# A change to a kernel

A Trainium2 kernel in raw Bass. Each change is traced through the code before it is run; then its result is given, and at the end why.

## The inputs

The reference program's inputs, by name, type and shape:

~~~text
x: float32 [2, 2048, 512]
cond_1024: float32 [2, 512]
L0_cond_attention_weights: float32 [512, 16]
L0_cond_temperature: float32 [1, 1, 16]
L0_cond_values: float32 [512, 16, 64]
L0_cond_operator: float32 [1024, 512]
L0_cond_ff1: float32 [1024, 512]
L0_cond_ff1_bias: float32 [1, 1, 512]
L0_cond_ff2: float32 [512, 512]
L0_cond_ff2_bias: float32 [1, 1, 512]
L0_cond_ln_gamma: float32 [512]
L0_cond_ln_beta: float32 [512]
L1_cond_w_ada: float32 [512, 3072]
L1_cond_b_ada: float32 [3072]
L1_cond_w_qkv: float32 [512, 1536]
L1_cond_b_qkv: float32 [1536]
L1_cond_w_out: float32 [512, 512]
L1_cond_b_out: float32 [512]
L1_cond_rel_table: float32 [32, 16]
L1_cond_w_mlp1: float32 [512, 2048]
L1_cond_b_mlp1: float32 [2048]
L1_cond_w_mlp2: float32 [2048, 512]
L1_cond_b_mlp2: float32 [512]
~~~

## The kernel

This version passes the check below. Parts that the changes do not touch are left out, as marked.

~~~python
import concourse.bass as bass
from concourse import mybir
from contextlib import ExitStack
FP32 = mybir.dt.float32
F32R = mybir.dt.float32r
ALU = mybir.AluOpType
ACT = mybir.ActivationFunctionType
AX = mybir.AxisListType
B, S, D = 2, 2048, 512
T = B * S
P = 128
KD = D // P
CH = 512
NCH = S // CH
TT = CH // P
# ... lines 16 to 18 left out
H1, HD = 16, 32
F1 = 4 * D
FB = F1 // P
NB = 32
QB = S // P
# ... lines 24 to 27 left out
START = 1
EPS_ATT, EPS_LN1, EPS_LN2 = 1e-30, 1e-6, 1e-6
SCALE = 1.0 / float(HD) ** 0.5
def f32(ap):
    return ap.bitcast(FP32)
# ... lines 33 to 45 left out
def relative_bias_and_ratio(nc, g):
    ctx = ExitStack()
    with ctx:
        def sb(name, shape, dt=FP32):
            return ctx.enter_context(nc.sbuf_tensor(name, shape, dt))
        def sem(name):
            return semaphore(nc, g, name)
        table = sb("table", [NB, H1])
        onehot = sb("onehot", [NB, 512])
        steps = sb("steps", [32, S])
# ... lines 56 to 63 left out
        dcol = sb("dcol", [32, 4, H1])
        dhi = sb("dhi", [32, H1], F32R)
        krows = sb("krows", [32, 2, S], F32R)
# ... lines 67 to 71 left out
        ps = ctx.enter_context(nc.psum_tensor("ps0", [P, 8, 512], FP32))
        table_in = sem("table_in")
        small_in = sem("small_in")
# ... lines 75 to 86 left out
        d_step = sem("d_step")
        krow_done = sem("krow_done")
        krow_out = [sem(f"krow_out{i}") for i in range(2)]
# ... lines 90 to 96 left out
        block = ctx.enter_context(nc.Block())
        skew = bass.AP(g["bias_rows"].tensor, P - 1, [[512 - 1, P], [P * 512, H1], [1, BAND]])
        @block.sync
        def _(sp):
# ... lines 101 to 103 left out
            sp.dma_start(w_att[:, :, :], g["w_att"].rearrange("(k p) h -> p k h", p=P)).then_inc(small_in, 16)
            sp.dma_start(steps[:, :], g["steps"]).then_inc(small_in, 16)
            sp.dma_start(masks[:, :], g["masks"]).then_inc(small_in, 16)
            sp.dma_start(counts[:, :], g["counts"].partition_broadcast(48)).then_inc(small_in, 16)
            for b in range(B):
                sp.dma_start(temp[32 * b:32 * b + H0, :], g["temp"]).then_inc(small_in, 16)
            sp.dma_start(temp[H0:32, :], g["temp"]).then_inc(small_in, 16)
# ... lines 111 to 113 left out
            for h in range(H1):
                sp.wait_ge(row_copied, h + 1 + START)
                sp.dma_start(g["bias_rows"][h], rows[:, h % 4, :]).then_inc(row_out[h % 4], 16)
            for n in range(2, B * NCH):
                sp.wait_ge(att_mm, n - 1 + START)
                b, c = n // NCH, n % NCH
# ... lines 120 to 131 stand in the diff
                sp.wait_ge(tr_copied, h + 1 + START)
                sp.dma_start(g["band_t"][h], band_t[:, h % 4, :]).then_inc(bt_out[h % 4], 16)
# ... lines 134 to 139 left out
            for i in range(4):
                sp.wait_ge(bt_out[i], 16 * (H1 // 4) + START)
            for i in range(2):
                sp.wait_ge(krow_out[i], 16 * (H1 // 2) + START)
        @block.tensor
        def _(pe):
            pe.wait_ge(table_in, 48 + START)
            pe.matmul(ps[:, 0, 0:H1], onehot[:, 0:1].to_broadcast([NB, P]), table[:, :], start=True, stop=True)
            pe.matmul(ps[:, 1, 0:H1], onehot[:, 510:511].to_broadcast([NB, P]), table[:, :],
                      start=True, stop=True).then_inc(far_mm, 1)
            for h in range(H1):
# ... lines 151 to 154 left out
            pe.wait_ge(small_in, 16 * 7 + START)
# ... lines 156 to 165 left out
            for h in range(H1):
# ... lines 167 to 173 left out
        def _(act):
            for h in range(H1):
                act.wait_ge(row_mm, h + 1 + START)
                if h >= 4:
                    act.wait_ge(row_out[h % 4], 16 * (h // 4) + START)
                act.activation(rows[:, h % 4, :], ps[:, 2 + h % 2, :], ACT.Copy).then_inc(row_copied, 1)
            act.wait_ge(att_zero, 1 + START)
            for n in range(B * NCH):
                b, c = n // NCH, n % NCH
                act.wait_ge(att_mm, n + 1 + START)
                act.activation(att[32 * b:32 * b + H0, c * CH:(c + 1) * CH], ps[32 * b:32 * b + H0, 4 + n % 2, :],
                               ACT.Copy).then_inc(att_copied, 1)
            act.wait_ge(r_step, 2 + START)
            act.activation(att[:, :], ratio[:, :], ACT.Exp).then_inc(e_done, 1)
            for h in range(H1):
                act.wait_ge(tr_mm, h + 1 + START)
                if h >= 4:
                    act.wait_ge(bt_out[h % 4], 16 * (h // 4) + START)
                act.activation(band_t[:, h % 4, :], ps[:, 6 + h % 2, 0:BAND], ACT.Copy).then_inc(tr_copied, 1)
        @block.vector
        def _(dve):
            dve.memset(att[:, :], 0.0).then_inc(att_zero, 1)
            dve.wait_ge(far_mm, 1 + START)
            for i in range(2):
                dve.tensor_copy(far[:, i, :], ps[:, i, 0:H1]).then_inc(far_done, 1)
            dve.wait_ge(far_done, 2 + START)
            dve.wait_ge(small_in, 16 * 7 + START)
            dve.tensor_tensor(dcol[:, 0, :], far[0:32, 1, :], far[0:32, 0, :], ALU.subtract).then_inc(d_step, 1)
            dve.wait_ge(d_step, 1 + START)
            dve.tensor_copy(dhi[:, :], dcol[:, 0, :]).then_inc(d_step, 1)
            dve.wait_ge(d_step, 2 + START)
            dve.tensor_tensor(dcol[:, 1, :], dcol[:, 0, :], f32(dhi[:, :]), ALU.subtract).then_inc(d_step, 1)
            dve.tensor_scalar(dcol[:, 2, :], f32(dhi[:, :]), masks[:, 0:1], masks[:, 2:3],
                              ALU.mult, ALU.add).then_inc(d_step, 1)
            dve.wait_ge(d_step, 4 + START)
# ... lines 209 to 214 stand in the diff
            dve.tensor_scalar(ratio[:, :], att[:, :], amax[:, :], temp[:, :], ALU.subtract, ALU.mult).then_inc(r_step, 1)
            dve.wait_ge(e_done, 1 + START)
            dve.tensor_tensor(den[:, :], att[:, :], counts[:, :], ALU.mult).then_inc(r_step, 1)
# ... lines 218 to 222 left out
            dve.tensor_tensor(ratio[:, :], att[:, :], counts[:, :], ALU.mult).then_inc(r_step, 1)
            dve.wait_ge(band_in, 16 + START)
            for i, (lo, hi) in enumerate(((0, 2 * P), (2 * P, BAND))):
# ... lines 226 to 239 stand in the diff
        def sb(name, shape, dt=FP32):
            return ctx.enter_context(nc.sbuf_tensor(name, shape, dt))
        def sem(name):
            return semaphore(nc, g, name)
        NS = 3
        stage = sb("stage", [P, NS, 2048])
# ... lines 246 to 253 left out
        gates = sb("gates", [P, 2, B, D])
        ps = ctx.enter_context(nc.psum_tensor("ps1", [P, 8, 512], FP32))
        cond_in = sem("cond_in")
        small_in = sem("small_in1")
# ... lines 258 to 271 left out
        block = ctx.enter_context(nc.Block())
        halves = lambda ap, k: ap[k * P:(k + 2) * P, :].rearrange("(k p) n -> p k n", p=P)
        four = lambda ap: ap.rearrange("(k p) n -> p k n", p=P)
        PIECES = [
# ... lines 276 to 283 left out
        NP = len(PIECES)
# ... lines 285 to 287 left out
        def _(sp):
            sp.dma_start(cond[:, :, :], g["cond_t"].rearrange("(k p) b -> p k b", p=P)).then_inc(cond_in, 16)
            for n in range(NP + 6):
                if n >= NS:
                    if n - NS < NP:
                        sp.wait_ge(lo_done, n - NS + 1 + START)
                    else:
                        sp.wait_ge(ada_mm, n - NS - NP + 1 + START)
                if n < NP:
                    src = PIECES[n][0]
                    dst = stage[:, n % NS, :].rearrange("p (k n) -> p k n", k=src.shape[1])
                else:
                    j = n - NP
                    src = four(g["w_ada"][:, j * D:(j + 1) * D])
                    dst = stage[:, n % NS, :].rearrange("p (k n) -> p k n", k=KD)
                sp.dma_start(dst, src).then_inc(stage_in[n % NS], 16)
                if n == 2:
                    sp.dma_start(ff1_bias[:, :], g["ff1_bias"]).then_inc(small_in, 16)
                    sp.dma_start(ada_cols[:, :, :], g["b_ada_cols"]).then_inc(small_in, 16)
                    for j, i in ROWS.items():
                        sp.dma_start(ada_rows[:, i, :], g["b_ada"][:, j * D:(j + 1) * D].partition_broadcast(P)
                                     ).then_inc(small_in, 16)
            sp.wait_ge(gate_done, 2 * B + START)
            sp.dma_start(g["gates"].rearrange("i b p n -> p i b n"), gates[:, :, :, :]).then_inc(gate_out, 16)
            sp.wait_ge(gate_out, 16 + START)
        @block.tensor
        def _(pe):
# ... lines 315 to 348 left out
        def _(act):
            act.wait_ge(cond_in, 16 + START)
            act.activation(silu[:, :, :], cond[:, :, :], ACT.Silu).then_inc(silu_done, 1)
            def piece(n):
                src, hi, _lo = PIECES[n]
                act.wait_ge(stage_in[n % NS], 16 * (n // NS + 1) + START)
                act.activation(hi, stage[:, n % NS, :].rearrange("p (k n) -> p k n", k=src.shape[1]),
                               ACT.Copy).then_inc(hi_done, 1)
            for n in range(3):
                piece(n)
            for m in range(MB):
                if m % 2 == 0:
                    piece(3 + m // 2)
                act.wait_ge(m_mm, m + 1 + START)
                act.activation(w["m_hi"][:, m, :], ps[:, 1 + m % 2, :], ACT.Copy).then_inc(m_hi_done, 1)
        @block.vector
        def _(dve):
# ... lines 366 to 368 left out
            dve.tensor_tensor(cond_lo[:, :, :], cond[:, :, :], f32(cond_hi[:, :, :]), ALU.subtract).then_inc(cond_split, 1)
            def piece(n):
                src, hi, lo = PIECES[n]
                dve.wait_ge(hi_done, n + 1 + START)
                dve.tensor_tensor(lo, stage[:, n % NS, :].rearrange("p (k n) -> p k n", k=src.shape[1]),
                                  f32(hi), ALU.subtract).then_inc(lo_done, 1)
            for n in range(3):
                piece(n)
            for m in range(MB):
# ... lines 378 to 380 left out
                dve.tensor_tensor(w["m_lo"][:, m, :], ps[:, 1 + m % 2, :], f32(w["m_hi"][:, m, :]),
                                  ALU.subtract).then_inc(m_lo_done, 1)
            dve.wait_ge(small_in, 16 * 4 + START)
# ... lines 384 to 398 left out
def first_layer(nc, g, w):
    ctx = ExitStack()
    with ctx:
        def sb(name, shape, dt=FP32):
            return ctx.enter_context(nc.sbuf_tensor(name, shape, dt))
        def sem(name):
            return semaphore(nc, g, name)
        NT = B * NCH
# ... lines 407 to 440 left out
        c_lo_done = sem("c_lo_done")
# ... lines 442 to 462 left out
        block = ctx.enter_context(nc.Block())
        @block.sync
        def _(sp):
# ... lines 466 to 476 left out
            def chunk(n, last):
                if not last:
                    sp.wait_ge(c_lo_done, n + 1 + START)
# ... lines 480 to 497 left out
            sp.dma_start(rows[:, 0, :], g["ln_gamma"].partition_broadcast(P)).then_inc(rows_in, 16)
            sp.dma_start(rows[:, 1, :], g["ln_beta"].partition_broadcast(P)).then_inc(rows_in, 16)
            sp.dma_start(rows[:, 2, :], g["ff2_bias"].partition_broadcast(P)).then_inc(rows_in, 16)
            sp.dma_start(keep[:, :], g["keep"].partition_broadcast(P)).then_inc(rows_in, 16)
# ... lines 502 to 510 left out
        def _(pe):
# ... lines 512 to 549 left out
        def _(act):
# ... lines 551 to 570 left out
        def _(dve):
# ... lines 572 to 639 left out
        def _(pool):
# ... lines 641 to 649 left out
            def chunk(n, last):
                for m in range(MB):
                    pool.wait_ge(attn_hi_done, n * MB + (m + 1) + START)
                    pool.tensor_tensor(a_lo[:, m % 3, :], attn[:, m % 2, :], f32(a_hi[:, m % 3, :]),
                                       ALU.subtract).then_inc(attn_lo_done, 1)
                    if m == 3:
                        residual(n)
                for f in range(KD):
                    pool.wait_ge(r_hi_done, n * KD + (f + 1) + START)
                    pool.tensor_tensor(r_lo[:, f, :], relu[:, f % 2, :], f32(r_hi[:, f, :]),
                                       ALU.subtract).then_inc(r_lo_done, 1)
                if not last:
                    prepare(n + 1)
                for t in range(TT):
                    pool.wait_ge(norm_done, n * TT + (t + 1) + START)
                    pool.tensor_tensor(z[:, t, :], z[:, t, :], rows[:, 0, :], ALU.mult).then_inc(gamma_done, 1)
# ... lines 666 to 670 left out
def project_qkv(nc, g):
    ctx = ExitStack()
    with ctx:
        def sb(name, shape, dt=FP32):
            return ctx.enter_context(nc.sbuf_tensor(name, shape, dt))
        def sem(name):
            return semaphore(nc, g, name)
        NT = B * NCH
# ... lines 679 to 681 left out
        stage = sb("stage3", [P, 2, 3 * D])
        xn = sb("xn3", [P, 2, TT, D])
# ... lines 684 to 695 left out
        small_in = sem("small_in3")
        w_in = [sem(f"w_in{i}") for i in range(2)]
        w_hi_done = sem("w_hi_done")
        w_lo_done = sem("w_lo_done")
# ... lines 700 to 719 left out
        block = ctx.enter_context(nc.Block())
        @block.sync
        def _(sp):
# ... lines 723 to 727 left out
            def chunk(n, s, last):
                if not last:
                    sp.wait_ge(tr_mm, n * KD + START)
                    sp.wait_ge(rope_done, n * 2 + START)
                    load(n + 1, 1 - s)
                for i, j in enumerate(ORDER):
                    hi, lo = (g["q_hi"], g["q_lo"]) if j < KD else (g["k_hi"], g["k_lo"])
                    r = j % KD * P
                    sp.wait_ge(qk_lo_done, n * NQK + (i + 1) + START)
                    for src, dst in ((qk_hi, hi), (qk_lo, lo)):
                        sp.dma_start(dst[bass.ds(n // NCH, 1), r:r + P, bass.ds((n % NCH) * CH, CH)]
                                     .rearrange("o p s -> p (o s)"),
                                     f32(src[:, i % 4, :])).then_inc(qk_out[i % 4], 16)
                for t in range(TT):
                    sp.wait_ge(v_done, n * TT + (t + 1) + START)
                    sp.dma_start(g["v_rows"][bass.ds(n * CH + t * P, P), :], vo[:, t % 2, :]).then_inc(v_out[t % 2], 16)
# ... lines 744 to 762 left out
        def _(pe):
# ... lines 764 to 801 left out
        def _(act):
# ... lines 803 to 810 left out
            def chunk(n, s, last):
                for i, j in enumerate(ORDER):
                    act.wait_ge(qk_mm, n * NQK + (i + 1) + START)
                    act.wait_ge(qk_lo_done, n * NQK + max(i - 3, 0) + START)
                    act.activation(qk[:, i % 4, :], ring[:, i % 2, :], ACT.Identity, bias=b_qk[:, j:j + 1],
                                   scale=SCALE if j < KD else 1.0).then_inc(qk_done, 1)
                if not last:
                    modulate(n + 1, 1 - s)
# ... lines 819 to 829 left out
        def _(dve):
# ... lines 831 to 870 left out
        def _(pool):
            def split_h(n, s):
                for k in range(KD):
                    pool.wait_ge(h_hi_done, n * KD + (k + 1) + START)
                    pool.tensor_tensor(h_lo[:, s, k, :], h[:, k % 2, :], f32(h_hi[:, s, k, :]),
                                       ALU.subtract).then_inc(h_lo_done, 1)
            def chunk(n, s, last):
                for i, j in enumerate(ORDER):
                    pool.wait_ge(qk_hi_done, n * NQK + (i + 1) + START)
                    pool.tensor_tensor(qk_lo[:, i % 4, :], qk[:, i % 4, :], f32(qk_hi[:, i % 4, :]),
                                       ALU.subtract).then_inc(qk_lo_done, 1)
                if not last:
                    split_h(n + 1, 1 - s)
            split_h(0, 0)
            with pool.Fori(0, NT // 2 - 1) as i:
                for s in range(2):
                    chunk(i * 2 + s, s, False)
            chunk(NT - 2, 0, False)
            chunk(NT - 1, 1, True)
def attention(nc, g):
    ctx = ExitStack()
    with ctx:
        def sb(name, shape, dt=FP32):
            return ctx.enter_context(nc.sbuf_tensor(name, shape, dt))
        def sem(name):
            return semaphore(nc, g, name)
# ... lines 897 to 947 left out
        block = ctx.enter_context(nc.Block())
        def segment(t):
            qc, kt = t // QB, t % QB
            lo, hi = max(kt - 1, 4 * qc), min(kt + 1, 4 * qc + 3)
# ... lines 952 to 964 left out
        def _(sp):
            def load(n, u):
# ... lines 967 to 969 left out
                for dst, i, src in parts:
                    sp.dma_start(f32(dst[HD * i:HD * i + HD, u, :, :]), rows(src)).then_inc(qk_in[u], 16)
# ... lines 972 to 980 left out
            def maxima(n, u):
                sp.wait_ge(mt_done, n * 2 + 2 + START)
                for i, src in enumerate((m_hi, m_lo)):
                    row = f32(q[MROW + i:MROW + i + 1, u, :, :]).rearrange("o a (t i r) -> o i (a t) r", i=P // SQ, r=SQ)
                    for j in range(P // SQ):
                        sp.dma_start(row[:, j], f32(src[SQ * j:SQ * j + SQ, :])).then_inc(m_in, 16)
# ... lines 987 to 1013 left out
        def _(pe):
# ... lines 1015 to 1026 left out
            def product(n, u, t):
# ... lines 1028 to 1031 left out
                first, last = kt == 0, kt == QB - 1
# ... lines 1033 to 1062 left out
        def _(act):
            def take(n, qc):
# ... lines 1065 to 1067 left out
                act.activation(cx[:, qc, :], av(qc), ACT.Copy).then_inc(cx_done, 1)
# ... lines 1069 to 1088 left out
        def _(dve):
# ... lines 1090 to 1104 left out
            def maxima(n):
# ... lines 1106 to 1116 left out
                dve.tensor_tensor(m_lo[:, :], nt[:, :], f32(m_hi[:, :]), ALU.subtract).then_inc(mt_done, 1)
            def add_band(n, u, t, a):
                lo, hi = segment(t)
                qc, kt = t // QB, t % QB
                bank = st(u, t, a)[:, (lo - 4 * qc) * P:(hi + 1 - 4 * qc) * P]
                dve.wait_ge(st_mm, n * (2 * STEP) + (2 * t + a + 1) + START)
                dve.tensor_tensor(bank, bank, wt[:, u, a, (lo - kt + 1) * P:(hi - kt + 2) * P],
# ... lines 1124 to 1147 left out
                unit(1, 1, e)
            with dve.Fori(0, LOOPS) as i:
                for u in range(SETS):
# ... lines 1151 to 1157 stand in the diff
            return ctx.enter_context(nc.sbuf_tensor(name, shape, dt))
        def sem(name):
            return semaphore(nc, g, name)
        NT = B * NCH
# ... lines 1162 to 1164 left out
        sums = sb("sums5", [B * H1 * NCH, CH])
        c = sb("c5", [P, 2, KD, CH])
        inv = sb("inv5", [P, 2, KD, CH])
        c_hi, c_lo = sb("c5_hi", [P, 2, KD, CH], F32R), sb("c5_lo", [P, 2, KD, CH], F32R)
        b_out = sb("b_out5", [P, D])
# ... lines 1170 to 1175 stand in the diff
        small_in = sem("small_in5")
        sums_in = sem("sums_in")
        inv_done = sem("inv_done")
        inv_out = sem("inv_out")
        c_in = [sem(f"c_in5{i}") for i in range(2)]
# ... lines 1181 to 1186 stand in the diff
        c_lo_done = sem("c_lo_done5")
        xb_done = sem("xb_done")
# ... lines 1189 to 1193 left out
        block = ctx.enter_context(nc.Block())
        @block.sync
        def _(sp):
# ... lines 1197 to 1199 left out
            def load_context(n, s):
                sp.dma_start(c[:, s, :, :], g["ctx_t"][bass.ds(n // NCH, 1), :, bass.ds((n % NCH) * CH, CH)]
                             .rearrange("o (k p) s -> p (o k) s", p=P)).then_inc(c_in[s], 16)
            def load_inverse(n, s):
                for h in range(HB):
# ... lines 1205 to 1215 stand in the diff
                sp.dma_start(tiles(g["x1_tiles"], n), x1[:, s, :, :]).then_inc(x2_out[s], 16)
            sp.dma_start(sums[:, :], g["sums"].rearrange("h (c s) -> (h c) s", s=CH)).then_inc(sums_in, 16)
            sp.dma_start(w[:, :, :], g["w_out"].rearrange("(k p) n -> p k n", p=P)).then_inc(w_in, 16)
            load_context(0, 0)
            load_x1(0, 0)
            sp.dma_start(b_out[:, :], g["b_out"].partition_broadcast(P)).then_inc(small_in, 16)
            sp.dma_start(gate[:, :, :], g["gates"][0].rearrange("b p n -> p b n")).then_inc(small_in, 16)
            sp.wait_ge(inv_done, 1 + START)
# ... lines 1224 to 1234 stand in the diff
        def _(pe):
            def chunk(n, s):
                pe.wait_ge(c_lo_done, n + 1 + START)
                for t in range(TT):
                    pe.wait_ge(gated, n * TT + max(t - 3, 0) + START)
                    for k in range(KD):
                        mm = matmul3(pe, ps[:, (4 * s + t) % 8, :], c_hi[:, s, k, t * P:(t + 1) * P],
                                     c_lo[:, s, k, t * P:(t + 1) * P], w_hi[:, k, :], w_lo[:, k, :],
                                     k == 0, k == KD - 1)
                    mm.then_inc(o_mm, 1)
            pe.wait_ge(w_lo_done, 1 + START)
            with pe.Fori(0, NT // 2) as i:
                for s in range(2):
                    chunk(i * 2 + s, s)
        @block.scalar
        def _(act):
            def split(n, s):
                act.wait_ge(c_done, n + 1 + START)
# ... lines 1253 to 1265 stand in the diff
                dve.wait_ge(c_in[s], n // 2 * 80 + 80 + START)
                dve.tensor_tensor(c[:, s, :, :], c[:, s, :, :], inv[:, s, :, :], ALU.mult).then_inc(c_done, 1)
            def chunk(n, s, last):
                if not last:
                    divide(n + 1, 1 - s)
                for t in range(TT):
                    dve.wait_ge(o_mm, n * TT + (t + 1) + START)
                    dve.wait_ge(x2_done, n * TT + t + START)
                    dve.tensor_tensor(yg[:, :], ps[:, (4 * s + t) % 8, :],
                                      gate[:, bass.ds(n // NCH, 1), :].rearrange("p o d -> p (o d)"),
                                      ALU.mult).then_inc(gated, 1)
# ... lines 1277 to 1282 stand in the diff
            dve.tensor_tensor(w_lo[:, :, :], w[:, :, :], f32(w_hi[:, :, :]), ALU.subtract).then_inc(w_lo_done, 1)
            dve.wait_ge(small_in, 32 + START)
            for b in range(B):
# ... lines 1286 to 1294 stand in the diff
            def chunk(n, s):
                pool.wait_ge(c_hi_done, n + 1 + START)
                pool.tensor_tensor(c_lo[:, s, :, :], c[:, s, :, :], f32(c_hi[:, s, :, :]), ALU.subtract).then_inc(c_lo_done, 1)
                pool.wait_ge(x_in[s], n // 2 * 16 + 16 + START)
                for t in range(TT):
                    pool.tensor_tensor(x1[:, s, t, :], x1[:, s, t, :],
                                       gate_b[:, bass.ds(n // NCH, 1), :].rearrange("p o d -> p (o d)"),
                                       ALU.add).then_inc(xb_done, 1)
            pool.wait_ge(gate_b_done, B + START)
# ... lines 1304 to 1310 stand in the diff
            return ctx.enter_context(nc.sbuf_tensor(name, shape, dt))
# ... lines 1312 to 1318 stand in the diff
        h = sb("h6", [P, 2, CH])
        h_hi, h_lo = sb("h6_hi", [P, KD, CH], F32R), sb("h6_lo", [P, KD, CH], F32R)
# ... lines 1321 to 1323 left out
        b1 = sb("b16", [P, FB])
        b2 = sb("b26", [P, D])
        gate = sb("gate6", [P, B, D])
        stats = sb("stats6", [P, TT, 6])
        mv = sb("mv6", [P, TT, 2])
        std = sb("std6", [P, TT, 1])
        rstd = sb("rstd6", [P, TT, 1])
# ... lines 1331 to 1337 stand in the diff
        small_in = sem("small_in6")
        xn_in = sem("xn_in6")
# ... lines 1340 to 1357 left out
        gated = sem("gated6")
        sum_done = sem("sum_done")
# ... lines 1360 to 1371 stand in the diff
            def load(n):
                sp.wait_ge(tr_mm, n * KD + START)
                sp.dma_start(xn[:, :, :], tile(g["x1_tiles"], n)).then_inc(xn_in, 16)
            def chunk(n, last):
# ... lines 1376 to 1395 stand in the diff
        @block.tensor
        def _(pe):
            def transposes(n):
                pe.wait_ge(norm_done, n * TT + TT + START)
                for k in range(KD):
                    pe.wait_ge(h_done, n * KD + max(k - 1, 0) + START)
                    for t in range(TT):
                        mm = pe.transpose(tr[:, k % 2, t * P:(t + 1) * P], xn[:, t, k * P:(k + 1) * P], g["ident_sb"][:, :])
                    mm.then_inc(tr_mm, 1)
            def up(n, j):
                pe.wait_ge(gelu_done, n * FB + max(j - 1, 0) + START)
                for k in range(KD):
                    mm = matmul3(pe, ring[:, j % 2, :], w1_hi[:, k, j * P:(j + 1) * P], w1_lo[:, k, j * P:(j + 1) * P],
                                 h_hi[:, k, :], h_lo[:, k, :], k == 0, k == KD - 1)
# ... lines 1410 to 1415 stand in the diff
                    matmul3(pe, acc[:, t, :], u_hi[:, j % 3, t * P:(t + 1) * P], u_lo[:, j % 3, t * P:(t + 1) * P],
                            w2_hi[:, j, :], w2_lo[:, j, :], j == 0, j == FB - 1).then_inc(down_mm, 1)
            def chunk(n, last):
                pe.wait_ge(h_lo_done, n * KD + KD + START)
                for j in range(FB + 2):
                    if j < FB:
                        up(n, j)
                    if j == FB and not last:
                        transposes(n + 1)
# ... lines 1425 to 1431 stand in the diff
        def _(act):
            def modulate(n):
                for k in range(KD):
                    act.wait_ge(tr_mm, n * KD + (k + 1) + START)
                    act.wait_ge(h_lo_done, n * KD + max(k - 1, 0) + START)
# ... lines 1437 to 1447 stand in the diff
                    act.wait_ge(u_lo_done, n * FB + max(j - 1, 0) + START)
                    act.activation(u[:, j % 2, :], ring[:, j % 2, :], ACT.Gelu_apprx_tanh,
# ... lines 1450 to 1467 stand in the diff
                    dve.wait_ge(mv_done, n * TT + START)
                dve.bn_stats(stats[:, t, :], xn[:, t, :]).then_inc(st_done, 1)
# ... lines 1470 to 1478 left out
            def norm(n, t):
                dve.wait_ge(rstd_done, n + 1 + START)
                dve.tensor_scalar(xn[:, t, :], xn[:, t, :], mv[:, t, 0:1], rstd[:, t, :],
                                  ALU.subtract, ALU.mult).then_inc(norm_done, 1)
            def split_h(n):
                dve.wait_ge(up_mm, n * FB + START)
# ... lines 1485 to 1487 left out
            def chunk(n, last):
                for j in range(FB):
# ... lines 1490 to 1495 stand in the diff
                        statistics(n + 1, j - (FB // 2 - TT))
                    if j == FB // 2:
                        moments(n + 1)
                    if j == FB - TT - 1:
                        reciprocals(n + 1)
                    if j >= FB - TT:
                        norm(n + 1, j - (FB - TT))
                if not last:
                    split_h(n + 1)
                for t in range(TT):
                    dve.wait_ge(down_mm, n * (FB * TT) + ((FB - 1) * TT + t + 1) + START)
                    dve.tensor_tensor(y[:, t, :], acc[:, t, :], b2[:, :], ALU.add).then_inc(y_done, 1)
                dve.wait_ge(x2_in, n * 16 + 16 + START)
                for t in range(TT):
# ... lines 1510 to 1518 stand in the diff
            moments(0)
            reciprocals(0)
# ... lines 1521 to 1527 stand in the diff
        def _(pool):
            def split_h(n):
                for k in range(KD):
                    pool.wait_ge(h_hi_done, n * KD + (k + 1) + START)
                    pool.tensor_tensor(h_lo[:, k, :], h[:, k % 2, :], f32(h_hi[:, k, :]), ALU.subtract).then_inc(h_lo_done, 1)
            def chunk(n, last):
                for j in range(FB):
                    pool.wait_ge(u_hi_done, n * FB + (j + 1) + START)
                    pool.tensor_tensor(u_lo[:, j % 3, :], u[:, j % 2, :], f32(u_hi[:, j % 3, :]),
                                       ALU.subtract).then_inc(u_lo_done, 1)
                if not last:
                    split_h(n + 1)
                for t in range(TT):
                    pool.wait_ge(y_done, n * TT + (t + 1) + START)
                    pool.tensor_tensor(y[:, t, :], y[:, t, :],
                                       gate[:, bass.ds(n // NCH, 1), :].rearrange("p o d -> p (o d)"),
                                       ALU.mult).then_inc(gated, 1)
            pool.wait_ge(small_in, 48 + START)
            split_h(0)
            with pool.Fori(0, NT - 1) as n:
                chunk(n, False)
            chunk(NT - 1, True)
def layers(nc, g):
    ctx = ExitStack()
    with ctx:
        def scratch(name, shape):
            return nc.dram_tensor(name, shape, FP32, kind="Internal").ap()
        g["bias_rows"] = scratch("bias_rows", [H1, P, 512])
        g["band"] = scratch("band_d", [H1, P, BAND])
        g["band_t"] = scratch("band_t_d", [H1, P, BAND])
        g["key_rows"] = scratch("key_rows", [H1, 32, S])
        g["ratio"] = scratch("ratio_d", [B * NCH, H0, CH])
        g["gates"] = scratch("gates_d", [2, B, P, D])
        g["x1_tiles"] = scratch("x1_d", [B * NCH, CH, D])
        g["xn_tiles"] = scratch("xn_d", [B * NCH, CH, D])
        g["ident_sb"] = ctx.enter_context(nc.sbuf_tensor("ident_sb", [P, P], FP32))
        g["mod_cols"] = ctx.enter_context(nc.sbuf_tensor("mod_cols", [P, 4, KD, B], FP32))
        g["bias1"] = ctx.enter_context(nc.sbuf_tensor("bias1", [P, KD, B], FP32))
# ... lines 1566 to 1568 left out
        with ExitStack() as inner:
            w = {}
            part = lambda name, shape: inner.enter_context(nc.sbuf_tensor(name, shape, F32R))
            w["v_hi"], w["v_lo"] = part("v_hi", [P, KD, HK]), part("v_lo", [P, KD, HK])
            w["m_hi"], w["m_lo"] = part("m_hi", [P, MB, D]), part("m_lo", [P, MB, D])
            w["fx_hi"], w["fx_lo"] = part("fx_hi", [P, KD, D]), part("fx_lo", [P, KD, D])
            w["f2_hi"], w["f2_lo"] = part("f2_hi", [P, KD, D]), part("f2_lo", [P, KD, D])
# ... lines 1576 to 1582 left out
        g["sums"] = scratch("sums_d", [B * H1, S])
        g["inverse_rows"] = scratch("inverse_d", [B * H1, S])
        g["inverse"] = g["inverse_rows"].rearrange("(b k h) s -> b h k s", b=B, h=P // HD)
        project_qkv(nc, g)
# ... lines 1587 to 1596 stand in the diff
    d = np.arange(512) - 255
    half, exact = NB // 2, NB // 4
    far = np.abs(d)
# ... lines 1600 to 1602 left out
    block = np.arange(S) // P
    j = np.arange(STEPS)[:, None]
    steps = np.concatenate([block[None] > j, block[None] > j, np.ones((2, S), bool)]).astype(f)
# ... lines 1606 to 1616 left out
    return {
        "onehot": onehot, "steps": steps, "here": here, "masks": masks, "keep": keep,
# ... lines 1619 to 1621 left out
def laid_out(inputs):
# ... lines 1623 to 1626 left out
    out = {
# ... lines 1628 to 1650 left out
        "w_mlp1": i["L1_cond_w_mlp1"],
# ... lines 1652 to 1670 left out
~~~

## The check

Each version is built for the chip and then run in the instruction-level simulator with its race detector on. The run must end, and the outputs must be finite and agree with the reference within bounds. A version can fail by a data race, a semaphore race, a deadlock, NaN or inf, wrong values, a read of memory that it has not written, or a refusal by the build. The simulator fills memory that was never written with NaN and refuses most reads of bytes that still belong to an earlier tile.

## Change 1, to the kernel above

~~~diff
--- before.py
+++ after.py
@@ -120,12 +120,12 @@
                 sp.dma_start(xt[:, n % 2, :, :],
                              g["x_t"][b, :, c * CH:(c + 1) * CH].rearrange("(k p) s -> p k s", p=P)
                              ).then_inc(x_in[n % 2], 16)
+                for h in range(3 * (n - 2), min(3 * (n - 1), H1)):
+                    sp.wait_ge(krow_done, h + 1 + START)
+                    sp.dma_start(g["key_rows"][h], f32(krows[:, h % 2, :])).then_inc(krow_out[h % 2], 16)
             for i in range(4):
                 sp.wait_ge(row_out[i], 16 * (H1 // 4) + START)
             sp.dma_start(band[:, :, :], skew).then_inc(band_in, 16)
-            for h in range(H1):
-                sp.wait_ge(krow_done, h + 1 + START)
-                sp.dma_start(g["key_rows"][h], f32(krows[:, h % 2, :])).then_inc(krow_out[h % 2], 16)
             sp.wait_ge(band_ready, 2 + START)
             sp.dma_start(g["band"].rearrange("h p n -> p h n"), band[:, :, :]).then_inc(band_out, 16)
             for h in range(H1):
@@ -209,6 +209,11 @@
             dve.scalar_tensor_tensor(out=dcol[:, 3, :], in0=dcol[:, 1, :], scalar=masks[:, 1:2], in1=dcol[:, 2, :],
                                      op0=ALU.mult, op1=ALU.add).then_inc(d_step, 1)
             dve.wait_ge(d_step, 5 + START)
+            for h in range(H1):
+                if h >= 2:
+                    dve.wait_ge(krow_out[h % 2], 16 * (h // 2) + START)
+                dve.tensor_scalar(krows[:, h % 2, :], steps[:, :], dcol[:, 3, h:h + 1], None,
+                                  ALU.mult).then_inc(krow_done, 1)
             dve.wait_ge(att_copied, B * NCH + START)
             dve.tensor_reduce(amax[:, :], att[:, :], AX.X, ALU.max).then_inc(r_step, 1)
             dve.wait_ge(r_step, 1 + START)
@@ -226,14 +231,6 @@
                 dve.tensor_tensor(band[:, :, lo:hi], band[:, :, lo:hi],
                                   far[:, i, :].unsqueeze(2).to_broadcast([P, H1, hi - lo]),
                                   ALU.subtract).then_inc(band_ready, 1)
-        @block.gpsimd
-        def _(pool):
-            pool.wait_ge(d_step, 5 + START)
-            for h in range(H1):
-                if h >= 2:
-                    pool.wait_ge(krow_out[h % 2], 16 * (h // 2) + START)
-                pool.tensor_scalar(krows[:, h % 2, :], steps[:, :], dcol[:, 3, h:h + 1], None,
-                                  ALU.mult).then_inc(krow_done, 1)
 def weights_and_conditioning(nc, g, w):
     ctx = ExitStack()
     with ctx:
@@ -1151,7 +1148,7 @@
                     pair(i * SETS + u, u)
             for n in range(LOOPS * SETS, PAIRS):
                 pair(n, n % SETS)
-def project_context(nc, g):
+def project_context(nc, g, w1):
     ctx = ExitStack()
     with ctx:
         def sb(name, shape, dt=FP32):
@@ -1170,6 +1167,7 @@
         gate = sb("gate5", [P, B, D])
         gate_b = sb("gate_b5", [P, B, D])
         x1 = sb("x15", [P, 2, TT, D])
+        w1_stage = sb("w1_stage", [P, 2, F1])
         yg = sb("yg5", [P, D])
         ps = ctx.enter_context(nc.psum_tensor("ps5", [P, 8, 512], FP32))
         w_in = sem("wo_in")
@@ -1181,6 +1179,9 @@
         x_in = [sem(f"x_in5{i}") for i in range(2)]
         w_hi_done = sem("wo_hi_done")
         w_lo_done = sem("wo_lo_done")
+        w1_in = [sem(f"w1_in{i}") for i in range(2)]
+        w1_hi_done = sem("w1_hi_done")
+        w1_lo_done = sem("w1_lo_done")
         gate_b_done = sem("gate_b_done")
         c_done = sem("c_done5")
         c_hi_done = sem("c_hi_done5")
@@ -1205,11 +1206,16 @@
                     src = g["inverse"][bass.ds(n // NCH, 1), h:h + 1, :, bass.ds((n % NCH) * CH, CH)]
                     sp.dma_start(inv[HD * h:HD * h + HD, s, :, :], src.rearrange("b h k s -> (b h k) s").partition_broadcast(HD)
                                  ).then_inc(c_in[s], 16)
-            def chunk(n, s, last):
-                if not last:
-                    sp.wait_ge(c_lo_done, n + START)
-                    load_context(n + 1, 1 - s)
-                    load_inverse(n + 1, 1 - s)
+            def load_w1(k):
+                if k >= 2:
+                    sp.wait_ge(w1_lo_done, k - 1 + START)
+                sp.dma_start(w1_stage[:, k % 2, :], g["w_mlp1"][k * P:(k + 1) * P, :]).then_inc(w1_in[k % 2], 16)
+            def chunk(n, s):
+                if not isinstance(n, int) or n + 2 < NT:
+                    sp.wait_ge(c_lo_done, n + 1 + START)
+                    load_context(n + 2, s)
+                    load_inverse(n + 2, s)
+                if not isinstance(n, int) or n + 1 < NT:
                     sp.wait_ge(x2_out[1 - s], (n + 1) // 2 * 16 + START)
                     load_x1(n + 1, 1 - s)
                 sp.wait_ge(x2_done, n * TT + TT + START)
@@ -1224,11 +1230,19 @@
             sp.dma_start(g["inverse_rows"].rearrange("h (c s) -> (h c) s", s=CH), sums[:, :]).then_inc(inv_out, 16)
             sp.wait_ge(inv_out, 16 + START)
             load_inverse(0, 0)
-            chunk(0, 0, False)
-            with sp.Fori(0, NT // 2 - 1) as i:
-                for j in range(2):
-                    chunk(i * 2 + (j + 1), 1 - j, False)
-            chunk(NT - 1, 1, True)
+            load_context(1, 1)
+            load_inverse(1, 1)
+            load_w1(0)
+            load_w1(1)
+            chunk(0, 0)
+            load_w1(2)
+            chunk(1, 1)
+            load_w1(3)
+            with sp.Fori(1, NT // 2 - 1) as i:
+                for s in range(2):
+                    chunk(i * 2 + s, s)
+            chunk(NT - 2, 0)
+            chunk(NT - 1, 1)
             for s in x2_out:
                 sp.wait_ge(s, 16 * NT // 2 + START)
         @block.tensor
@@ -1253,13 +1267,24 @@
                 if not isinstance(n, int) or n >= 2:
                     act.wait_ge(o_mm, (n - 1) * TT + START)
                 act.activation(c_hi[:, s, :, :], c[:, s, :, :], ACT.Copy).then_inc(c_hi_done, 1)
+            def upper_w1(k):
+                act.wait_ge(w1_in[k % 2], k // 2 * 16 + 16 + START)
+                act.activation(w1["hi"][:, k, :], w1_stage[:, k % 2, :], ACT.Copy).then_inc(w1_hi_done, 1)
             act.wait_ge(w_in, 16 + START)
             act.activation(w_hi[:, :, :], w[:, :, :], ACT.Copy).then_inc(w_hi_done, 1)
             split(0, 0)
             split(1, 1)
-            with act.Fori(0, NT // 2 - 1) as i:
-                for j in range(2):
-                    split(i * 2 + (j + 2), j)
+            upper_w1(0)
+            upper_w1(1)
+            split(2, 0)
+            split(3, 1)
+            upper_w1(2)
+            split(4, 0)
+            upper_w1(3)
+            split(5, 1)
+            with act.Fori(3, NT // 2) as i:
+                for s in range(2):
+                    split(i * 2 + s, s)
         @block.vector
         def _(dve):
             def divide(n, s):
@@ -1277,6 +1302,10 @@
                     dve.wait_ge(xb_done, n * TT + (t + 1) + START)
                     dve.wait_ge(gated, n * TT + (t + 1) + START)
                     dve.tensor_tensor(x1[:, s, t, :], x1[:, s, t, :], yg[:, :], ALU.add).then_inc(x2_done, 1)
+            def lower_w1(k):
+                dve.wait_ge(w1_hi_done, k + 1 + START)
+                dve.tensor_tensor(w1["lo"][:, k, :], w1_stage[:, k % 2, :], f32(w1["hi"][:, k, :]),
+                                  ALU.subtract).then_inc(w1_lo_done, 1)
             dve.wait_ge(sums_in, 16 + START)
             dve.reciprocal(sums[:, :], sums[:, :]).then_inc(inv_done, 1)
             dve.wait_ge(w_hi_done, 1 + START)
@@ -1286,9 +1315,17 @@
                 dve.tensor_tensor(gate_b[:, b, :], gate[:, b, :], b_out[:, :], ALU.mult).then_inc(gate_b_done, 1)
             divide(0, 0)
             chunk(0, 0, False)
-            with dve.Fori(0, NT // 2 - 1) as i:
-                for j in range(2):
-                    chunk(i * 2 + (j + 1), 1 - j, False)
+            lower_w1(0)
+            lower_w1(1)
+            chunk(1, 1, False)
+            chunk(2, 0, False)
+            lower_w1(2)
+            chunk(3, 1, False)
+            lower_w1(3)
+            with dve.Fori(2, NT // 2 - 1) as i:
+                for s in range(2):
+                    chunk(i * 2 + s, s, False)
+            chunk(NT - 2, 0, False)
             chunk(NT - 1, 1, True)
         @block.gpsimd
         def _(pool):
@@ -1304,7 +1341,7 @@
             with pool.Fori(0, NT // 2) as i:
                 for s in range(2):
                     chunk(i * 2 + s, s)
-def mlp(nc, g):
+def mlp(nc, g, w1):
     ctx = ExitStack()
     with ctx:
         def sb(name, shape, dt=FP32):
@@ -1312,7 +1349,7 @@
         def sem(name):
             return semaphore(nc, g, name)
         NT = B * NCH
-        w1_hi, w1_lo = sb("w1_hi", [P, KD, F1], F32R), sb("w1_lo", [P, KD, F1], F32R)
+        w1_hi, w1_lo = w1["hi"], w1["lo"]
         w2_hi, w2_lo = sb("w2_hi", [P, FB, D], F32R), sb("w2_lo", [P, FB, D], F32R)
         xn = sb("xn6", [P, TT, D])
         x2 = sb("x26", [P, TT, D])
@@ -1331,7 +1368,6 @@
         eps = sb("eps6", [P, 1])
         ps = ctx.enter_context(nc.psum_tensor("ps6", [P, 8, 512], FP32))
         acc, ring, tr = ps[:, 0:4, :], ps[:, 4:6, :], ps[:, 6:8, :]
-        stage = [xn, x2]
         w_in = [sem(f"w_in6{i}") for i in range(2)]
         w_hi_done = sem("w_hi_done6")
         w_lo_done = sem("w_lo_done6")
@@ -1360,12 +1396,9 @@
         out_sent = sem("out_sent")
         nc.all_engine_barrier()
         block = ctx.enter_context(nc.Block())
-        PIECES = [(g["w_mlp1"][k * P:(k + 1) * P, :].rearrange("p (t n) -> p t n", t=TT),
-                   w1_hi[:, k, :].rearrange("p (t n) -> p t n", t=TT), w1_lo[:, k, :].rearrange("p (t n) -> p t n", t=TT))
-                  for k in range(KD)]
-        PIECES += [(g["w_mlp2"][4 * j * P:4 * (j + 1) * P, :].rearrange("(t p) n -> p t n", p=P),
-                    w2_hi[:, 4 * j:4 * j + 4, :], w2_lo[:, 4 * j:4 * j + 4, :]) for j in range(FB // 4)]
-        NP = len(PIECES)
+        stage = [x2, y]
+        piece = lambda ap, i: ap[:, 4 * i:4 * i + 4, :]
+        NP = FB // 4
         @block.sync
         def _(sp):
             tile = lambda src, n: src[bass.ds(n, 1), :, :].rearrange("o (t p) d -> p (o t) d", p=P)
@@ -1376,20 +1409,22 @@
                 if not last:
                     load(n + 1)
                 sp.wait_ge(out_sent, n * 16 + START)
+                if isinstance(n, int) and n == 0:
+                    sp.wait_ge(w_lo_done, NP + START)
                 sp.dma_start(x2[:, :, :], tile(g["x1_tiles"], n)).then_inc(x2_in, 16)
                 sp.wait_ge(sum_done, n * TT + TT + START)
                 sp.dma_start(tile(g["out_tiles"], n), x2[:, :, :]).then_inc(out_sent, 16)
-            for n, (src, _hi, _lo) in enumerate(PIECES):
-                if n >= 2:
-                    sp.wait_ge(w_lo_done, n - 1 + START)
-                sp.dma_start(stage[n % 2][:, :, :], src).then_inc(w_in[n % 2], 16)
-                if n == 1:
-                    sp.dma_start(b1[:, :], g["b_mlp1_cols"]).then_inc(small_in, 16)
-                    sp.dma_start(b2[:, :], g["b_mlp2"].partition_broadcast(P)).then_inc(small_in, 16)
-                    sp.dma_start(gate[:, :, :], g["gates"][1].rearrange("b p n -> p b n")).then_inc(small_in, 16)
-            sp.wait_ge(w_lo_done, NP + START)
             load(0)
-            with sp.Fori(0, NT - 1) as n:
+            sp.dma_start(b1[:, :], g["b_mlp1_cols"]).then_inc(small_in, 16)
+            sp.dma_start(b2[:, :], g["b_mlp2"].partition_broadcast(P)).then_inc(small_in, 16)
+            sp.dma_start(gate[:, :, :], g["gates"][1].rearrange("b p n -> p b n")).then_inc(small_in, 16)
+            for i in range(NP):
+                if i >= 2:
+                    sp.wait_ge(w_lo_done, i - 1 + START)
+                sp.dma_start(stage[i % 2][:, :, :], piece(g["w_mlp2"].rearrange("(t p) n -> p t n", p=P), i)
+                             ).then_inc(w_in[i % 2], 16)
+            chunk(0, False)
+            with sp.Fori(1, NT - 1) as n:
                 chunk(n, False)
             chunk(NT - 1, True)
             sp.wait_ge(out_sent, 16 * NT + START)
@@ -1410,6 +1445,8 @@
                 mm.then_inc(up_mm, 1)
             def down(n, j):
                 pe.wait_ge(u_lo_done, n * FB + (j + 1) + START)
+                if isinstance(n, int) and n == 0:
+                    pe.wait_ge(w_lo_done, j // 4 + 1 + START)
                 for t in range(TT):
                     if j == 0:
                         pe.wait_ge(y_done, n * TT + START)
@@ -1425,7 +1462,8 @@
                     if j >= 2:
                         down(n, j - 2)
             transposes(0)
-            with pe.Fori(0, NT - 1) as n:
+            chunk(0, False)
+            with pe.Fori(1, NT - 1) as n:
                 chunk(n, False)
             chunk(NT - 1, True)
         @block.scalar
@@ -1437,11 +1475,16 @@
                     act.activation(h[:, k % 2, :], tr[:, k % 2, :], ACT.Identity,
                                    bias=g["mod_cols"][:, 3, k, bass.ds(n // NCH, 1)],
                                    scale=g["mod_cols"][:, 2, k, bass.ds(n // NCH, 1)]).then_inc(h_done, 1)
+            def upper(i):
+                act.wait_ge(w_in[i % 2], i // 2 * 16 + 16 + START)
+                act.activation(piece(w2_hi, i), stage[i % 2][:, :, :], ACT.Copy).then_inc(w_hi_done, 1)
             def deviation(n):
                 act.wait_ge(mv_done, n * TT + TT + START)
                 act.activation(std[:, :, :], mv[:, :, 1:2], ACT.Sqrt, bias=eps[:, :]).then_inc(std_done, 1)
             def chunk(n, last):
                 for j in range(FB):
+                    if isinstance(n, int) and n == 0 and j in (2, 4):
+                        upper(j // 2 + 1)
                     if j == FB // 2 + 2 and not last:
                         deviation(n + 1)
                     act.wait_ge(up_mm, n * FB + (j + 1) + START)
@@ -1450,18 +1493,22 @@
                                    bias=b1[:, j:j + 1]).then_inc(gelu_done, 1)
                 if not last:
                     modulate(n + 1)
-            for n, (_src, hi, _lo) in enumerate(PIECES):
-                act.wait_ge(w_in[n % 2], n // 2 * 16 + 16 + START)
-                act.activation(hi, stage[n % 2][:, :, :], ACT.Copy).then_inc(w_hi_done, 1)
             act.wait_ge(small_in, 48 + START)
             act.wait_ge(eps_done, 1 + START)
             deviation(0)
             modulate(0)
-            with act.Fori(0, NT - 1) as n:
+            upper(0)
+            upper(1)
+            chunk(0, False)
+            with act.Fori(1, NT - 1) as n:
                 chunk(n, False)
             chunk(NT - 1, True)
         @block.vector
         def _(dve):
+            def lower(i):
+                dve.wait_ge(w_hi_done, i + 1 + START)
+                dve.tensor_tensor(piece(w2_lo, i), stage[i % 2][:, :, :], piece(f32(w2_hi[:, :, :]), i),
+                                  ALU.subtract).then_inc(w_lo_done, 1)
             def statistics(n, t):
                 if t == 0:
                     dve.wait_ge(xn_in, n * 16 + 16 + START)
@@ -1490,6 +1537,8 @@
                     dve.wait_ge(gelu_done, n * FB + (j + 1) + START)
                     dve.wait_ge(down_mm, n * (FB * TT) + max(j - 2, 0) * TT + START)
                     dve.tensor_copy(u_hi[:, j % 3, :], u[:, j % 2, :]).then_inc(u_hi_done, 1)
+                    if isinstance(n, int) and n == 0 and j in (3, 5):
+                        lower(j // 2 + 1)
                     if last:
                         continue
                     if FB // 2 - TT <= j < FB // 2:
@@ -1510,9 +1559,6 @@
                     dve.wait_ge(gated, n * TT + (t + 1) + START)
                     dve.tensor_tensor(x2[:, t, :], x2[:, t, :], y[:, t, :], ALU.add).then_inc(sum_done, 1)
             dve.memset(eps[:, :], EPS_LN2).then_inc(eps_done, 1)
-            for n, (_src, hi, lo) in enumerate(PIECES):
-                dve.wait_ge(w_hi_done, n + 1 + START)
-                dve.tensor_tensor(lo, stage[n % 2][:, :, :], f32(hi), ALU.subtract).then_inc(w_lo_done, 1)
             dve.wait_ge(small_in, 48 + START)
             for t in range(TT):
                 statistics(0, t)
@@ -1521,7 +1567,10 @@
             for t in range(TT):
                 norm(0, t)
             split_h(0)
-            with dve.Fori(0, NT - 1) as n:
+            lower(0)
+            lower(1)
+            chunk(0, False)
+            with dve.Fori(1, NT - 1) as n:
                 chunk(n, False)
             chunk(NT - 1, True)
         @block.gpsimd
@@ -1587,10 +1636,11 @@
         give_back(nc, g)
         attention(nc, g)
         give_back(nc, g)
-        project_context(nc, g)
+        w1 = {part: ctx.enter_context(nc.sbuf_tensor("w1_" + part, [P, KD, F1], F32R)) for part in ("hi", "lo")}
+        project_context(nc, g, w1)
         give_back(nc, g)
         g["out_tiles"] = g["out"].rearrange("b (c s) d -> (b c) s d", c=NCH)
-        mlp(nc, g)
+        mlp(nc, g, w1)
 def shape_constants():
     import numpy as np
     f = np.float32
~~~

### Trace

1. The hunks, in order.
   - The bias phase moves the `krows` products from the Pool to the vector queue and the `key_rows` stores into the sync queue's `n` loop (`krow_done`, `krow_out`).
   - `project_context` takes `w1` and gains `w1_stage`, `w1_in`, `w1_hi_done`, `w1_lo_done`. Its sync queue prefetches context two chunks ahead (`c`, `inv`, `c_in`).
   - Its scalar and vector queues gain `upper_w1` and `lower_w1`, and their loops are peeled.
   - `mlp` takes `w1`, stages `w_mlp2` through `[x2, y]`, and places `upper`, `lower` and PE waits inside a peeled chunk 0.
   - `layers` allocates `w1` outside both functions.

2. Key rows, coverage. With B*NCH = 8, `range(3 * (n - 2), min(3 * (n - 1), H1))` gives 0–2 at n=2, 3–5 at n=3, 6–8 at n=4, 9–11 at n=5, 12–14 at n=6, and 15 at n=7. All sixteen rows go out once. The closing waits ask 16*8 on each `krow_out`, and eight stores land on each.

3. Key rows, ordering. Could the vector queue now block something that the stores need? Row h=2 waits for `krow_out[0]` at 16, so for store 0, issued at n=2 after `att_mm` reaches 1. The printed attention copies on the scalar queue need `att_zero`, issued first on the vector queue, and `att_mm`. The PE's inner lines are left out, but the old vector queue itself stood at `att_copied` 8 at this point, so its later work was not needed for `att_mm`. Slot reuse is one store per slot at a time, since store 2 needs `krow_done` 3. `steps` is covered by `small_in` 16*7: w_att, steps, masks, counts, two temps and the last temp make seven. `dcol[:, 3]` is covered by `d_step` 5. The F32R output with a [32,1] scalar is legal on VectorE. No cycle appears.

4. Space in `project_context`, KiB per partition: sums 2, c 16, inv 16, c_hi and c_lo 32, b_out 2, gate and gate_b 8, x1 16, w1_stage 16, yg 2, the two w1 parts 64. That is 174. `w`, `w_hi`, `w_lo` are declared in left-out lines; their uses imply 8 each, giving 198. The identity and columns add under 1. The Trainium skill's SBUF page gives about 208 usable, so roughly 9 remain. In `mlp` the 64 KiB of w1 merely moves outward, so its peak does not grow.

5. Context prefetch. `chunk(0, 0)` waits `c_lo_done` 1, then refills slot 0 with chunk 2. Is anyone still reading `c[:, 0]`? The Pool's `c_lo` waits `c_hi_done`, which follows the scalar read, which follows `c_done` from the divide; thus `c` and `inv` are both finished. Each refill adds 16 + 4*16 = 80 to `c_in[s]`, and the divide waits `n // 2 * 80 + 80`: 80 at n=0, 160 at n=2, 320 at n=6. A refill is never in flight beside the previous one on that semaphore. The Fori covers n=2..5, loading contexts 4..7; chunks 6 and 7 load none. `x2_out[1 - s]` asks 0 at n=0, 16 at n=1 (slot 0 stored once), 48 at n=6 (slot 1 stored at 1, 3, 5). These agree.

6. The w1 pieces. Piece 2 overwrites stage slot 0 after `w1_lo_done` 1, so after `lower_w1(0)`, itself after `upper_w1(0)`; piece 3 likewise at 2. `w1_in` is per slot: 16 and then 32. Shapes are [128, 2048] throughout, and both inputs of the subtraction start at partition 0.

7. Could the queues lock here? Scalar: split 0, 1, upper 0, 1, split 2, 3, upper 2, split 4, upper 3, split 5, then 6 and 7. Vector: divide 0, chunk 0 (divide 1), lower 0, 1, chunk 1 (divide 2), chunk 2 (divide 3), lower 2, chunk 3 (divide 4), lower 3, chunks 4–7.
   - lower 0 needs upper 0, which needs split 1 and so divide 1, already issued.
   - lower 2 needs upper 2, behind split 3, fed by divide 3 and `o_mm` 8 from PE chunk 1. Upper 2 needs piece 2, sent after sync chunk 0 and lower 0.
   - Context 3 is loaded in sync chunk 1, behind `load_w1(2)`, which needs only lower 0.
   - lower 3 needs upper 3, behind split 4, fed by divide 4; context 4 is loaded in sync chunk 2, after `load_w1(3)` and lower 1.
   - Split 5 follows upper 3, and divide 5 follows lower 3, which needs only upper 3.
   No wait points forward in a circle. The scalar Fori(3, 4) covers 6 and 7; the vector Fori(2, 3) covers 4 and 5.

8. Carry-over of w1. No queue waits for `w1_lo_done` 3 or 4. Does the PE in `mlp` read unfinished lows? Chunks 4–7 follow lower 3 on the vector queue. The Trainium skill's PSUM page calls VectorE's queue strict FIFO, and the sync queue waits for the final `x2_done` before its last store and waits that store out. `mlp` then starts with `nc.all_engine_barrier()`. The names and memory are the same dictionary entries, held by the outer `ctx`. All four k pieces are written.

9. `mlp` staging. NP = 16//4 = 4; slices are [128, 4, 512], matching x2 and, by its uses, y (its declaration is left out). Pieces 0, 2 use x2 and 1, 3 use y. Piece 2 waits `w_lo_done` 1, piece 3 waits 2. At j=2, 4 the scalar queue runs upper 2, 3 (`j // 2 + 1`); at j=3, 5 the vector queue runs lower 2, 3. Does the real x2 load overwrite a staged piece? It waits `w_lo_done` 4 in chunk 0. Does y's first result overwrite piece 3? Lower 3 is earlier on the vector queue, and `down_mm` from j=15 follows the PE's wait for `w_lo_done` 4. Both uses are ordered.

10. `mlp` waits. `down(0, j)` waits `w_lo_done` j//4+1: 1 at j=0, 2 at j=4, 4 at j=15. Vector j=3 needs `down_mm` 4, hence down 0, which needs only piece 0; j=5 needs 12, downs 0–2, again piece 0. Upper 2 at scalar j=2 needs lower 0, done before chunk 0. `transposes(1)` needs norms at j≥12, whose statistics need `xn_in` 32; `load(1)` is issued after piece 3, which needs only lower 1. Later chunks need no wait because the PE has passed 4.

11. Removed setup. The old w1 staging through xn is gone, so `load(0)` going first, after the barrier, meets no writer. `small_in` still totals 48 and is waited by scalar, vector and Pool. The Pool's `Fori(0, NT - 1)` covers the same chunks as the peeled queues.

12. Weighing: no fault was found. The riskiest new access is staging `w_mlp2` in x2 and y while chunk 0 runs. It is held by `sp.wait_ge(w_lo_done, NP + START)` and the PE's `j // 4 + 1` wait. Residual doubt is the left-out declarations behind the space sum and the handover at the phase boundary. A pass is forecast.

Verdict before the run: it passes the check (chance of passing: 83 in 100).

### Result

The version passed the check.

## Why change 1 passed

A near version deadlocked:

~~~text
DeadlockException: Deadlock detected!
simulate(): machine quiescent with 5 timeline(s) still parked — deadlock:
  Core 0: DVE waits for SP, SP waits for DVE.
  The program has branches, so an instruction said to be still to come may never run.
  Core 0: DVE is stuck at I-40871 (EventSemaphore, just before kernel.py:1516): small_in6 (Sem104) is 17 and must be >= 49. SP I-38815 (DMACopy, kernel.py:1424) would add 16, but comes 2 instructions after I-38812, where SP is stuck; 1 more instruction would add to it.
[cut]
~~~

From that version to this one:

~~~diff
--- before.py
+++ after.py
@@ -1417,4 +1417,6 @@
             load(0)
             sp.dma_start(b1[:, :], g["b_mlp1_cols"]).then_inc(small_in, 16)
+            sp.dma_start(b2[:, :], g["b_mlp2"].partition_broadcast(P)).then_inc(small_in, 16)
+            sp.dma_start(gate[:, :, :], g["gates"][1].rearrange("b p n -> p b n")).then_inc(small_in, 16)
             for i in range(NP):
                 if i >= 2:
@@ -1422,6 +1424,4 @@
                 sp.dma_start(stage[i % 2][:, :, :], piece(g["w_mlp2"].rearrange("(t p) n -> p t n", p=P), i)
                              ).then_inc(w_in[i % 2], 16)
-            sp.dma_start(b2[:, :], g["b_mlp2"].partition_broadcast(P)).then_inc(small_in, 16)
-            sp.dma_start(gate[:, :, :], g["gates"][1].rearrange("b p n -> p b n")).then_inc(small_in, 16)
             chunk(0, False)
             with sp.Fori(1, NT - 1) as n:
~~~

The easiest place to break was the order of the sync queue at the start of `mlp`. That queue now sends four `w_mlp2` pieces through two buffers, so from `i = 2` it stops at `sp.wait_ge(w_lo_done, i - 1 + START)`. The first `w_lo_done` comes from `lower(0)`, which stands on the vector queue behind `dve.wait_ge(small_in, 48 + START)`. Everything that wait counts must therefore be issued before the piece loop stops.

Here it is: the loads of `b1`, `b2` and `gate` each add 16 and stand before `for i in range(NP)`. With START = 1 the semaphore reaches 49 whatever the pieces do.

The near version issued `b2` and `gate` after the loop. Its message shows `small_in6` at 17, which is START plus the single `b1` load, where 49 was needed. SP was stuck with the next adding DMA two instructions further on, and one more after that. The printed part of the message does not give SP's wait; the code makes it `w_lo_done` at `i = 2`, which `lower(0)` alone can meet. The deciding rule comes from the code: each queue runs its waits in order, so an increment behind a blocked wait never arrives.

On a chip. No chip run of this version is shown, and a pass in the simulator leaves that open.

The trace in hindsight. The forecast was right. Step 9's piece waits and step 11's count of 48 touch the place that decides, but neither says that the three small loads must precede the piece loop's first wait; step 10 assumes lower 0 "done before chunk 0" without following it back to `small_in`.

Step 8 is right in "No queue waits for `w1_lo_done` 3 or 4": `lower_w1` makes four increments and `load_w1(3)` waits for 2, so 3 and 4 are indeed unwaited; the statement holds.

Steps 3, 4 and 9 rest on left-out lines: the PE's attention work, the declarations of `w`, `w_hi`, `w_lo`, and that of `y`. The pass settles those doubts for the simulator: space, shapes and the handover of w1.

To carry over. When weight staging is moved behind other waits on an in-order queue, check that every load counted by a consumer's wait that stands ahead of its release is issued before the first staging wait that this consumer itself must release.
